# A change to a kernel

A Trainium2 kernel in raw Bass. Each change is traced through the code before it is run; then its result is given, and at the end why.

## The inputs

From the reference program:

~~~python
kernel_name = 'mk_seq_preln_d2_jaxref_r4_515e0a'
~~~

The reference program's inputs, by name, type and shape:

~~~text
L0_attn_x: float32 [4, 1024, 256]
L0_attn_W_in: float32 [256, 1024]
L0_attn_W_A: float32 [512, 16]
L0_attn_W_B: float32 [512, 16]
L0_attn_W_C: float32 [512, 16]
L0_attn_W_out: float32 [512, 256]
L0_attn_norm_w: float32 [512]
L0_ffn_gate_w: float32 [8, 256]
L0_ffn_gate_b: float32 [8]
L0_ffn_w1: float32 [8, 256, 512]
L0_ffn_b1: float32 [8, 512]
L0_ffn_w2: float32 [8, 512, 256]
L0_ffn_b2: float32 [8, 256]
L1_attn_W_qkv: float32 [768, 256]
L1_attn_W_o: float32 [256, 256]
L1_ffn_Wr: float32 [256, 16]
L1_ffn_Wg: float32 [16, 256, 128]
L1_ffn_Wu: float32 [16, 256, 128]
L1_ffn_Wd: float32 [16, 128, 256]
L1_ffn_Sg: float32 [256, 256]
L1_ffn_Su: float32 [256, 256]
L1_ffn_Sd: float32 [256, 256]
~~~

## The kernel

This version passes the check below. Parts that the changes do not touch are left out, as marked.

~~~python
import concourse.bass as bass
from concourse import mybir
from contextlib import ExitStack
FP32 = mybir.dt.float32
FP32R = mybir.dt.float32r
BF16 = mybir.dt.bfloat16
U32 = mybir.dt.uint32
ALU = mybir.AluOpType
ACT = mybir.ActivationFunctionType
AXX = mybir.AxisListType.X
P = 128
H = P // 2
BATCH, SEQ, DM = 4, 1024, 256
TOK = BATCH * SEQ
NT = TOK // P
TPB = SEQ // P
# ... lines 17 to 32 left out
    def wait(self):
        self.eng.wait_ge(self.sem, self.base + self.k)
# ... lines 35 to 42 left out
def wait(eng, sem, value):
    if not isinstance(value, int) or value > 0:
        eng.wait_ge(sem, value)
# ... lines 46 to 65 left out
def constants(nc, sb, sem):
# ... lines 67 to 81 left out
    with nc.Block() as block:
        @block.gpsimd
        def _(pool):
# ... lines 85 to 101 left out
            nc.gpsimd.tensor_scalar(neg_mid0[0:32, :], neg_tri[0:32, :], 1.0, None, ALU.add).then_inc(made, 1)
            for p0, p1 in ((0, 32), (32, 64), (64, 96)):
                nc.gpsimd.tensor_scalar(neg_mid1[p0:p1, H:P], neg_tri[p0:p1, H:P], 1.0, None, ALU.add).then_inc(made, 1)
# ... lines 105 to 112 left out
def front(nc, sb, pb, sem, c, x_in, w_in_dram, w_abc_dram, w_out_dram, norm_w_dram, x1_dram, w_gate_dram, gate_b_dram,
          gathered, kept, E, fetch):
    ident, mhalf, one, neg_one, causal4 = c["ident"], c["mhalf"], c["one"], c["neg_one"], c["causal4"]
    B4, C = BATCH, TPB
# ... lines 117 to 219 left out
    (ln_steps, var_ready, rstd_ready, xn_ready, tx_done, xnt_ready, xz_done, sig_ready, gated_ready, xi_ready, xit_done,
     xit_ready, abc_done, abc_ready) = (sem("p_" + n) for n in (
        "ln_steps", "var_ready", "rstd_ready", "xn_ready", "tx_done", "xnt_ready", "xz_done", "sig_ready", "gated_ready",
        "xi_ready", "xit_done", "xit_ready", "abc_done", "abc_ready"))
    (clipped, ea_ready, cum_done, exps_ready, bx_ready, bxt_done, bxt_ready, c0_done, c0_ready, c1_done, c1_ready, cp_done,
     cp_ready, s_done, scores_ready, y_done, ys_ready, sq_ready, sq_summed, o_done, ms_ready, rms_ready, x1_ready, st_done,
     state_ready) = (sem("p_" + n) for n in (
        "clipped", "ea_ready", "cum_done", "exps_ready", "bx_ready", "bxt_done", "bxt_ready", "c0_done", "c0_ready",
        "c1_done", "c1_ready", "cp_done", "cp_ready", "s_done", "scores_ready", "y_done", "ys_ready", "sq_ready",
        "sq_summed", "o_done", "ms_ready", "rms_ready", "x1_ready", "st_done", "state_ready"))
    (r_ln_steps, r_var_ready, r_rstd_ready, r_xn_ready, rt_done, r_xnt_ready, logits_done, logits_taken, soft_steps,
     shifted_ready, exp_ready, top_steps, both_ready, rank_done, row_ready, place_steps, pos_ready, kept_ready, list_steps,
     list_ready, padded) = (sem("p_" + n) for n in (
        "r_ln_steps", "r_var_ready", "r_rstd_ready", "r_xn_ready", "rt_done", "r_xnt_ready", "logits_done", "logits_taken",
        "soft_steps", "shifted_ready", "exp_ready", "top_steps", "both_ready", "rank_done", "row_ready", "place_steps",
# ... lines 235 to 242 left out
    def of_chunk(tile, ch):
        return tile[:].rearrange("p (b k) i -> p b k i", k=C)[:, :, ch, :]
    def live(ch):
        return 0 <= ch < C
    with nc.Block() as block:
        @block.sync
        def _(sp):
# ... lines 250 to 267 left out
            for ch in range(C):
                store(ch)
                if ch + 3 < C:
# ... lines 271 to 275 left out
            for s in range(2):
                sp.wait_ge(x1_stored[s], 16 * (C // 2))
            sp.wait_ge(padded, 32 * E)
        @block.gpsimd
        def _(pool):
# ... lines 281 to 286 left out
            def gate(k, b):
                n = B4 * k + b
                pool.wait_ge(gated_ready, n + 1)
                pool.wait_ge(sig_ready, 2 * n + 2)
                nc.gpsimd.tensor_tensor(xi[:, k % 2, b, :], xi[:, k % 2, b, :], sig_z[:, n % 2, :],
                                        ALU.mult).then_inc(xi_ready, 1)
# ... lines 293 to 315 left out
            for k in range(C + 3):
                q, r, u = k - 1, k - 2, k - 3
                if live(k):
                    gate(k, 0)
                if live(r):
                    rsqrt_x1(r)
                if live(k):
                    gate(k, 1)
                    gate(k, 2)
# ... lines 325 to 330 left out
                if live(k):
                    gate(k, 3)
# ... lines 333 to 344 left out
            for s in range(2):
                pool.wait_ge(scattered[s], 32 * B4 * (C // 2))
        @block.vector
        def _(dve):
# ... lines 349 to 353 left out
            def measure_x(k):
# ... lines 355 to 362 left out
                nc.vector.tensor_scalar(var_eps[:], mean_var[:, :, 1], LN_EPS, None, ALU.add).then_inc(var_ready, 1)
            def normalise_x(k, b):
                if b == 0:
                    dve.wait_ge(rstd_ready, k + 1)
                wait(dve, tx_done, B4 * (k - 1) + b + 1)
                nc.vector.tensor_scalar(xn[:, b, :], x_t[:, k % 3, b, :], mean_var[:, b, 0:1], rstd[:, b:b + 1],
                                        ALU.subtract, ALU.mult).then_inc(xn_ready, 1)
            def gate(k, b):
                n = B4 * k + b
                dve.wait_ge(sig_ready, 2 * n + 1)
                wait(dve, st_done, k - 1)
                nc.vector.tensor_tensor(xi[:, k % 2, b, :], ps_h[0][:], sig_a[:, n % 2, :], ALU.mult).then_inc(gated_ready, 1)
            def clip(q):
                dve.wait_ge(abc_ready, B4 * (q + 1))
                wait(dve, ea_ready, q)
                nc.vector.tensor_scalar(a_clip[:], abc[:, q % 2, :, 0:NS], -5.0, 0.0, ALU.max, ALU.min).then_inc(clipped, 1)
            def operands(q):
                dve.wait_ge(exps_ready, 3 * q + 2)
# ... lines 381 to 398 left out
            def mean_square(q, b):
# ... lines 400 to 402 left out
                nc.vector.tensor_scalar(ms[:, n % 2:n % 2 + 1], ps_o[:, DM:DM + 1], 1.0 / DI, RMS_EPS, ALU.mult,
                                        ALU.add).then_inc(ms_ready, 1)
            def add(q, b):
                n = B4 * q + b
                dve.wait_ge(rms_ready, n + 1)
                if b == 0:
                    wait(dve, x1_stored[q % 2], 16 * (q // 2))
                nc.vector.scalar_tensor_tensor(out=x1[:, q % 2, b, :], in0=ps_o[:, 0:DM], scalar=rms[:, n % 2:n % 2 + 1],
                                               in1=x_t[:, q % 3, b, :], op0=ALU.mult, op1=ALU.add).then_inc(x1_ready, 1)
            def update_state(q):
                dve.wait_ge(st_done, q + 1)
                nc.vector.scalar_tensor_tensor(out=state[:], in0=state[:], scalar=decay[:, q % 2:q % 2 + 1],
                                               in1=ps_s[:].rearrange("p b t -> p (b t)"), op0=ALU.mult,
                                               op1=ALU.add).then_inc(state_ready, 1)
            def measure_x1(r):
# ... lines 418 to 425 left out
                nc.vector.tensor_scalar(r_var_eps[:], r_mean_var[:, :, 1], LN_EPS, None, ALU.add).then_inc(r_var_ready, 1)
            def normalise_x1(r):
                dve.wait_ge(r_rstd_ready, r + 1)
                wait(dve, scattered[r % 2], 32 * B4 * (r // 2))
                for b in range(B4):
                    last = nc.vector.tensor_scalar(r_xn[:, r % 2, b, :], x1[:, r % 2, b, :], r_mean_var[:, b, 0:1],
                                                   r_rstd[:, b:b + 1], ALU.subtract, ALU.mult)
                last.then_inc(r_xn_ready, 1)
            def soften(r):
                soft_chain.at(r)
                dve.wait_ge(logits_done, r + 1)
                nc.vector.tensor_tensor(logits[:], ps_logits, gate_b[:].unsqueeze(1).broadcast_to([P, B4, E]),
                                        ALU.add).then_inc(logits_taken, 1)
                dve.wait_ge(logits_taken, r + 1)
# ... lines 440 to 443 left out
            def choose(u):
# ... lines 445 to 457 left out
                nc.vector.tensor_copy(of_chunk(best_all, u), best_f[:]).then_inc(kept_ready, 1)
                top_chain.link(nc.vector.tensor_tensor(hot[:].rearrange("p b i e -> p (b i) e"),
                                                       experts[:].unsqueeze(1).broadcast_to([P, 2 * B4, E]),
                                                       best_f[:].rearrange("p b i -> p (b i)").unsqueeze(2).broadcast_to([P, 2 * B4, E]),
                                                       ALU.is_equal))
                wait(dve, rank_done, u)
                nc.vector.tensor_tensor(both[:, 0:B4], hot[:, :, 0, :], hot[:, :, 1, :], ALU.add).then_inc(both_ready, 1)
            def place(u):
                place_chain.at(u)
                dve.wait_ge(rank_done, u + 1)
                wait(dve, row_ready, 2 * u)
                nc.vector.tensor_tensor(row[:], free_row[:].unsqueeze(1).broadcast_to([P, B4, E]),
                                        ps_rank[:, 0:B4 * E].rearrange("p (b e) -> p b e", e=E), ALU.add).then_inc(row_ready, 1)
                dve.wait_ge(row_ready, 2 * u + 1)
                nc.vector.tensor_tensor(free_row[:], free_row[:], ps_rank[:, B4 * E:(B4 + 1) * E], ALU.add).then_inc(row_ready, 1)
                place_chain.link(nc.vector.tensor_tensor(hot_row[:], hot[:], row[:].unsqueeze(2).broadcast_to([P, B4, 2, E]), ALU.mult))
                place_chain.link(nc.vector.reduce_sum(pos_f[:], hot_row[:], AXX))
                wait(dve, scattered[u % 2], 32 * B4 * (u // 2))
                nc.vector.tensor_copy(pos[:, u % 2], pos_f[:]).then_inc(pos_ready, 1)
                nc.vector.tensor_copy(of_chunk(pos_f_all, u), pos_f[:]).then_inc(kept_ready, 1)
            measure_x(0)
            for b in range(B4):
                normalise_x(0, b)
            dve.wait_ge(w_out_loaded, 32)
            for j in range(KI):
                nc.vector.tensor_scalar(w_out[:, j, :], w_out[:, j, :], norm_w[:, j:j + 1], None, ALU.mult).then_inc(w_steps, 1)
            dve.wait_ge(zeroed, 8)
            dve.wait_ge(set_up, 10)
            dve.wait_ge(w_gate_loaded, 32)
            for k in range(C + 3):
                q, r, u = k - 1, k - 2, k - 3
                if live(q):
                    operands(q)
                if live(q - 1) and live(q):
                    update_state(q - 1)
                if live(k):
                    gate(k, 0)
                if live(r):
                    measure_x1(r)
                if live(k):
# ... lines 498 to 534 stand in the diff
                if live(q):
                    add(q, 2)
                if live(r):
                    soften(r)
                if live(q):
                    mean_square(q, 3)
                    add(q, 3)
            chain = Chain(dve, list_steps, 19)
            chain.at(0)
            dve.wait_ge(row_ready, 2 * C)
            dve.wait_ge(kept_ready, 3 * C)
            nc.vector.tensor_copy(pad_row[:], free_row[0:1, :]).then_inc(list_ready, 1)
            chain.link(nc.vector.tensor_tensor(count[:], free_row[:], region[:], ALU.subtract))
            chain.link(nc.vector.tensor_scalar(count_i[:], count[:], float(P - 1), None, ALU.add))
            chain.link(nc.vector.tensor_scalar(count_i[:], count_i[:], P.bit_length() - 1, None, ALU.logical_shift_right))
            chain.link(nc.vector.tensor_copy(n_tiles[:], count_i[:]))
            chain.link(nc.vector.tensor_tensor_scan(end[:], one_e[:], n_tiles[:], 0.0, ALU.mult, ALU.add))
            chain.link(nc.vector.tensor_tensor(passed, index[:].unsqueeze(2).broadcast_to([1, n_list, E]),
                                               end[0:1].unsqueeze(1).broadcast_to([1, n_list, E]), ALU.is_ge))
            chain.link(nc.vector.reduce_sum(which[:], passed, AXX))
            chain.link(nc.vector.tensor_tensor(passed_n, passed, n_tiles[0:1].unsqueeze(1).broadcast_to([1, n_list, E]), ALU.mult))
            chain.link(nc.vector.reduce_sum(start, passed_n, AXX))
            chain.link(nc.vector.tensor_tensor(start, index[:], start, ALU.subtract))
            chain.link(nc.vector.tensor_scalar(start, start, float(P), None, ALU.mult))
            chain.link(nc.vector.scalar_tensor_tensor(out=first_row, in0=which[:], scalar=float(CAP), in1=start,
                                                      op0=ALU.mult, op1=ALU.add))
            nc.vector.tensor_scalar(tile_list[0:1, 0, :], which[:], float(E - 1), None, ALU.min).then_inc(list_ready, 1)
            nc.vector.tensor_copy(tile_list[0:1, 1, :], first_row).then_inc(list_ready, 1)
            chain.link(nc.vector.tensor_tensor(moved[:], end[:], n_tiles[:], ALU.subtract))
            chain.link(nc.vector.tensor_scalar(moved[:], moved[:], float(P), None, ALU.mult))
            chain.link(nc.vector.tensor_tensor(moved[:], moved[:], region[:], ALU.subtract))
            chain.link(nc.vector.tensor_tensor(hot_all, experts[:].unsqueeze(1).broadcast_to([P, 2 * NT, E]),
                                               best_all[:].rearrange("p t i -> p (t i)").unsqueeze(2).broadcast_to([P, 2 * NT, E]),
                                               ALU.is_equal))
            chain.link(nc.vector.tensor_tensor(hot_all, hot_all, moved[:].unsqueeze(1).broadcast_to([P, 2 * NT, E]), ALU.mult))
            chain.link(nc.vector.reduce_sum(shift[:].rearrange("p t i -> p (t i)"), hot_all, AXX))
            chain.link(nc.vector.tensor_tensor(shift[:], shift[:], pos_f_all[:], ALU.add))
            nc.vector.tensor_copy(pos_all[:], shift[:]).then_inc(list_ready, 1)
            dve.wait_ge(list_ready, 4)
        @block.scalar
        def _(act):
            def copy_x(k, b):
                n = B4 * k + b
                act.wait_ge(tx_done, n + 1)
                wait(act, xz_done, 2 * (n - 1))
                nc.scalar.activation(xnt[:, n % 2], ps_ta[:, 0:KD, :], ACT.Copy).then_inc(xnt_ready, 1)
            def gate_a(k, b):
                n = B4 * k + b
                act.wait_ge(xz_done, 2 * n + 1)
# ... lines 584 to 590 left out
            def copy_xi(k, b):
                n = B4 * k + b
                act.wait_ge(xit_done, n + 1)
                wait(act, abc_done, n - 1)
                nc.scalar.activation(xit[:, n % 2], ps_ta[:], ACT.Copy).then_inc(xit_ready, 1)
            def copy_abc(k, b):
                n = B4 * k + b
                act.wait_ge(abc_done, n + 1)
                wait(act, bx_ready, 5 * (k - 1))
                nc.scalar.activation(abc[:, k % 2, b, :], ps_abc, ACT.Copy).then_inc(abc_ready, 1)
# ... lines 601 to 608 left out
            def exp_sums(q):
# ... lines 610 to 612 left out
                nc.scalar.activation(e_inv[:].rearrange("p b n -> p (b n)"), ps_cum[:, 0:S4], ACT.Exp,
                                     scale=-1.0).then_inc(exps_ready, 1)
                nc.scalar.activation(e_all[:].rearrange("p i b n -> p (i b n)"), ps_cum[:, S4:5 * S4],
                                     ACT.Exp).then_inc(exps_ready, 1)
                nc.scalar.activation(decay[:, q % 2:q % 2 + 1], ps_cum[:, 5 * S4:5 * S4 + 1], ACT.Exp).then_inc(exps_ready, 1)
# ... lines 618 to 633 left out
                act.wait_ge(y_done, n + 1)
                wait(act, o_done, n - 1)
                nc.scalar.activation(ys[:, n % 2], ps_y[:], ACT.Copy).then_inc(ys_ready, 1)
                act.wait_ge(ys_ready, n + 1)
                wait(act, sq_summed, n)
                nc.scalar.activation(sq[:], ys[:, n % 2], ACT.Square).then_inc(sq_ready, 1)
            def copy_x1(r, kd):
                act.wait_ge(rt_done, 2 * r + kd + 1)
                wait(act, logits_done, r)
                nc.scalar.activation(r_xnt[:, kd], ps_tb[:], ACT.Copy).then_inc(r_xnt_ready, 1)
            act.wait_ge(x_loaded[0], 16)
            act.wait_ge(w_in_loaded, 16)
            fetch(act)
            copy_x(0, 0)
            for k in range(C + 3):
                q, r = k - 1, k - 2
                if live(k):
                    gate_a(k, 0)
                if live(q):
                    copy_bxt(q)
                if live(k):
                    copy_x(k, 1)
                    gate_z(k, 0)
                if live(q):
                    copy_c0(q)
                if live(k):
                    gate_a(k, 1)
                if live(q):
                    copy_c1(q)
                if live(k):
                    gate_z(k, 1)
                    copy_xi(k, 0)
                if live(q):
                    copy_cp(q)
                if live(k):
                    copy_x(k, 2)
                    copy_abc(k, 0)
                    gate_a(k, 2)
                if live(q):
                    take(q, 0)
                if live(k):
# ... lines 675 to 684 stand in the diff
                if live(q):
# ... lines 686 to 700 stand in the diff
                    copy_x(k + 1, 0)
                if live(r):
                    soften(r)
                if live(k):
                    exp_sums(k)
        @block.tensor
        def _(pe):
            def turn_x(k, b):
                n = B4 * k + b
                pe.wait_ge(xn_ready, n + 1)
                if b == 0:
                    wait(pe, xit_ready, n)
                elif b == 1:
                    pe.wait_ge(xnt_ready, n)
                else:
                    pe.wait_ge(xit_ready, n - 1)
                for j in range(KD):
                    last = nc.tensor.transpose(ps_ta[:, j, :], xn[:, b, j * P:(j + 1) * P], ident[:])
                last.then_inc(tx_done, 1)
            def go_in(k, b, h):
                n = B4 * k + b
                if h == 0:
                    pe.wait_ge(xnt_ready, n + 1)
                    wait(pe, gated_ready, n)
                else:
                    wait(pe, sig_ready, 2 * n)
                for j in range(KD):
                    last = nc.tensor.matmul(ps_h[h][:], xnt[:, n % 2, j, :], w_in[:, j, h * DI:(h + 1) * DI],
                                            start=(j == 0), stop=(j == KD - 1))
                last.then_inc(xz_done, 1)
            def turn_xi(k, b):
                n = B4 * k + b
                pe.wait_ge(xi_ready, n + 1)
                if b < B4 - 1:
                    pe.wait_ge(xnt_ready, n + 2)
                else:
                    pe.wait_ge(xit_ready, n)
                for j in range(KI):
                    last = nc.tensor.transpose(ps_ta[:, j, :], xi[:, k % 2, b, j * P:(j + 1) * P], ident[:])
                last.then_inc(xit_done, 1)
            def states(k, b):
                n = B4 * k + b
                pe.wait_ge(xit_ready, n + 1)
                if b == 0:
                    wait(pe, exps_ready, 3 * k)
                elif b == 2 and live(k - 3):
                    pe.wait_ge(row_ready, 2 * (k - 2))
                else:
                    pe.wait_ge(abc_ready, n)
                for j in range(KI):
                    last = nc.tensor.matmul(ps_abc, xit[:, n % 2, j, :], w_abc[:, j, :], start=(j == 0), stop=(j == KI - 1))
                last.then_inc(abc_done, 1)
            def cumulate(q):
                pe.wait_ge(ea_ready, q + 1)
                wait(pe, logits_taken, q - 1)
                for i, m in enumerate(("neg_own", "neg_mid0", "neg_mid1", "neg_suf", "neg_tri")):
                    nc.tensor.matmul(ps_cum[:, i * S4:(i + 1) * S4], c[m][:], ea[:, :, 0:NS], start=True, stop=True)
                nc.tensor.matmul(ps_cum[:, 5 * S4:5 * S4 + 1], ea[:].rearrange("p b n -> p (b n)"), neg_one[:],
                                 start=True, stop=True).then_inc(cum_done, 1)
            def turn_bx(q):
                pe.wait_ge(bx_ready, 5 * q + 1)
                if q >= 2:
                    pe.wait_ge(r_xnt_ready, 2 * (q - 1))
# ... lines 764 to 780 left out
                nc.tensor.matmul(ps_s[0:H], bxt[:, 0:H], c0t[:], start=True, stop=True)
                pe.wait_ge(c1_ready, q + 1)
                nc.tensor.matmul(ps_s[H:P, :, H:P], bxt[:, H:P], c1t[:], start=True, stop=True).then_inc(s_done, 1)
            def turn_cp(q):
                pe.wait_ge(bx_ready, 5 * q + 4)
                for b in range(B4):
                    last = nc.tensor.transpose(ps_tb[:, b, :], masked(diag["p"], b), ident[:])
                last.then_inc(cp_done, 1)
            def scan(q, b):
                n = B4 * q + b
                if b == 0:
                    pe.wait_ge(scores_ready, 2 * q + 2)
                    pe.wait_ge(cp_ready, q + 1)
                wait(pe, ys_ready, n)
                for j in range(KI):
                    d = slice(j * P, (j + 1) * P)
                    nc.tensor.matmul(ps_y[:, j, :], xi[:, q % 2, b, d], scores[:, b, :], start=True, stop=False)
                    last = nc.tensor.matmul(ps_y[:, j, :], state[:, d], cpt[:, b, :], start=False, stop=True)
                last.then_inc(y_done, 1)
            def go_out(q, b):
                n = B4 * q + b
                pe.wait_ge(ys_ready, n + 1)
                wait(pe, x1_ready, n)
                for j in range(KI):
                    nc.tensor.matmul(ps_o[:, 0:DM], ys[:, n % 2, j, :], w_out[:, j, :], start=(j == 0), stop=(j == KI - 1))
                pe.wait_ge(sq_summed, n + 1)
                nc.tensor.matmul(ps_o[:, DM:DM + 1], sq_sum[:, n % 2, :], one[:], start=True, stop=True).then_inc(o_done, 1)
            def new_state(q):
                pe.wait_ge(bx_ready, 5 * q + 5)
                for b in range(B4):
                    last = nc.tensor.matmul(ps_s[b * NP:(b + 1) * NP].rearrange("p b t -> p (b t)"), bsm[:, b, :],
                                            xi[:, q % 2, b, :], start=True, stop=True)
                last.then_inc(st_done, 1)
            def turn_x1(r, kd):
                pe.wait_ge(r_xn_ready, r + 1)
                if kd == 1:
                    pe.wait_ge(r_xnt_ready, 2 * r + 1)
                elif live(r + 1):
                    pe.wait_ge(cp_ready, r + 2)
                else:
                    pe.wait_ge(r_xnt_ready, 2 * r)
# ... lines 822 to 845 stand in the diff
                for j in range(1, B4 + 1):
                    last = nc.tensor.matmul(ps_rank[:, j * E:], all_ones[:], tiles[:, 0:(B4 + 1 - j) * E], start=False, stop=(j == B4))
                last.then_inc(rank_done, 1)
            pe.wait_ge(w_in_loaded, 16)
            turn_x(0, 0)
            for k in range(C + 3):
                q, r, u = k - 1, k - 2, k - 3
                if live(k):
                    go_in(k, 0, 0)
                if live(q):
                    turn_bx(q)
                if live(k):
                    turn_x(k, 1)
                    go_in(k, 0, 1)
                if live(q):
                    turn_c0(q)
                if live(k):
                    go_in(k, 1, 0)
                if live(q):
                    turn_c1(q)
                if live(k):
                    go_in(k, 1, 1)
                    turn_xi(k, 0)
                if live(q):
                    score(q)
                    turn_cp(q)
                if live(k):
                    turn_x(k, 2)
                    if k == 0:
                        pe.wait_ge(w_abc_loaded, 16)
                    states(k, 0)
                    go_in(k, 2, 0)
                if live(q):
                    if q == 0:
                        pe.wait_ge(w_steps, KI)
                    scan(q, 0)
                if live(k):
# ... lines 883 to 920 stand in the diff
                    go_out(q, 3)
                if live(k):
                    cumulate(k)
                if live(q + 1) and live(q):
                    new_state(q)
def route(nc, sb, pb, sem, c, name, E, x_dram, xn_dram, gathered, w_gate_dram, gate_b_dram, kept, attn=None, fetch=None):
    ident, mhalf, ones_row = c["ident"], c["mhalf"], c["ones_row"]
    pos_all, prob_all, tile_list = kept["pos"], kept["prob"], kept["tiles"]
    n_list = 2 * NT + E
    biased = gate_b_dram is not None
    w_gate = sb(name + "w_gate", [P, KD, E])
    gate_b = sb(name + "gate_b", [1, E])
    x_t = sb(name + "x_t", [P, 2, G, DM])
    stats = sb(name + "stats", [P, G, 6])
    mean_var = sb(name + "mean_var", [P, G, 2])
    var_eps = sb(name + "var_eps", [P, G])
    rstd = sb(name + "rstd", [P, G])
    xn = sb(name + "xn", [P, 2, G, DM])
    xs = sb(name + "xs", [P, 2, G, DM])
    xnt = sb(name + "xnt", [P, KD, G * P])
    top = sb(name + "top", [P, G])
    shifted = sb(name + "shifted", [P, G, E])
    expd = sb(name + "expd", [P, G, E])
    total = sb(name + "total", [P, G])
    inv = sb(name + "inv", [P, G])
    probs = sb(name + "probs", [P, G, E])
    best = sb(name + "best", [P, G, 8])
    best_at = sb(name + "best_at", [P, G, 8], U32)
    best_f = sb(name + "best_f", [P, G, 2])
    hot = sb(name + "hot", [P, 2, G, 2, E])
    both = sb(name + "both", [P, 2, G, E], BF16)
    free_row = sb(name + "free_row", [P, E])
    row = sb(name + "row", [P, G, E])
    hot_row = sb(name + "hot_row", [P, G, 2, E])
    pos_f = sb(name + "pos_f", [P, G, 2])
    pos = sb(name + "pos", [P, 2, G, 2], U32)
    experts = sb(name + "experts", [P, E])
    zeros = sb(name + "zeros", [P, DM])
    before = sb(name + "before", [P, P], BF16)
    all_ones = sb(name + "all_ones", [P, P], BF16)
    region = sb(name + "region", [P, E])
    count = sb(name + "count", [P, E])
    count_i = sb(name + "count_i", [P, E], U32)
    n_tiles = sb(name + "n_tiles", [P, E])
    one_e = sb(name + "one_e", [P, E])
    end = sb(name + "end", [P, E])
# ... lines 967 to 991 left out
    (scaled_ready, wo_done, x_ready, ln_steps, var_ready, rstd_ready, xn_ready, xnt_done, xnt_ready,
     logits_done, shifted_ready, exp_ready, top_steps, both_ready, rank_done, row_ready, place_steps, pos_ready,
     kept_ready, xs_ready, list_steps, list_ready) = (sem(name + n) for n in (
        "scaled_ready", "wo_done", "x_ready", "ln_steps", "var_ready", "rstd_ready", "xn_ready",
        "xnt_done", "xnt_ready", "logits_done", "shifted_ready", "exp_ready", "top_steps", "both_ready", "rank_done",
        "row_ready", "place_steps", "pos_ready", "kept_ready", "xs_ready", "list_steps", "list_ready"))
# ... lines 998 to 1003 left out
    with nc.Block() as block:
# ... lines 1005 to 1073 left out
        def _(dve):
# ... lines 1075 to 1082 left out
            def normalise(g, k, s):
                if attn:
                    dve.wait_ge(wo_done, g + 1)
                    wait(dve, x_stored[s], 16 * k)
                    nc.vector.tensor_tensor(x_t[:, s], res[:, s], ps_wo[:], ALU.add).then_inc(x_ready, 1)
# ... lines 1088 to 1097 left out
                nc.vector.tensor_scalar(var_eps[:], mean_var[:, :, 1], LN_EPS, None, ALU.add).then_inc(var_ready, 1)
# ... lines 1099 to 1106 left out
            def choose(g, k, s):
                top_chain.at(g)
                dve.wait_ge(logits_done, g + 1)
# ... lines 1110 to 1130 left out
                nc.vector.tensor_tensor(both[:, s], hot[:, s, :, 0, :], hot[:, s, :, 1, :], ALU.add).then_inc(both_ready, 1)
            def place(g, k, s):
                place_chain.at(g)
                dve.wait_ge(rank_done, g + 1)
                wait(dve, row_ready, 2 * g)
                nc.vector.tensor_tensor(row[:], free_row[:].unsqueeze(1).broadcast_to([P, G, E]), ps_rank[:, 0:G, :],
                                        ALU.add).then_inc(row_ready, 1)
                dve.wait_ge(row_ready, 2 * g + 1)
                nc.vector.tensor_tensor(free_row[:], free_row[:], ps_rank[:, G, :], ALU.add).then_inc(row_ready, 1)
                place_chain.link(nc.vector.tensor_tensor(hot_row[:], hot[:, s], row[:].unsqueeze(2).broadcast_to([P, G, 2, E]), ALU.mult))
                place_chain.link(nc.vector.reduce_sum(pos_f[:], hot_row[:], AXX))
                wait(dve, scattered[s], 32 * G * k)
                nc.vector.tensor_copy(pos[:, s], pos_f[:]).then_inc(pos_ready, 1)
                nc.vector.tensor_copy(pos_f_all[:, bass.ts(g, G), :], pos_f[:]).then_inc(kept_ready, 1)
            dve.wait_ge(set_up, 9)
            pipeline(dve, NG, [nothing, scale, normalise, nothing, choose, place], order=(5, 4, 2, 1))
            chain = Chain(dve, list_steps, 19)
            chain.at(0)
            dve.wait_ge(row_ready, 2 * NG)
# ... lines 1150 to 1152 left out
            chain.link(nc.vector.tensor_scalar(count_i[:], count[:], float(P - 1), None, ALU.add))
            chain.link(nc.vector.tensor_scalar(count_i[:], count_i[:], P.bit_length() - 1, None, ALU.logical_shift_right))
            chain.link(nc.vector.tensor_copy(n_tiles[:], count_i[:]))
            chain.link(nc.vector.tensor_tensor_scan(end[:], one_e[:], n_tiles[:], 0.0, ALU.mult, ALU.add))
# ... lines 1157 to 1163 left out
            chain.link(nc.vector.scalar_tensor_tensor(out=first_row[:], in0=which[:], scalar=float(CAP), in1=start[:],
                                                      op0=ALU.mult, op1=ALU.add))
# ... lines 1166 to 1175 left out
            chain.link(nc.vector.tensor_tensor(shift[:], shift[:], pos_f_all[:], ALU.add))
# ... lines 1177 to 1179 left out
        def _(pe):
# ... lines 1181 to 1191 left out
            def gate(g, k, s):
                pe.wait_ge(xn_ready, g + 1)
                wait(pe, xnt_ready, g)
                for kd in range(KD):
                    for j in range(G):
                        last = nc.tensor.transpose(ps_xnt[:, kd, j * P:(j + 1) * P], xn[:, s, j, kd * P:(kd + 1) * P], ident[:])
                last.then_inc(xnt_done, 1)
                pe.wait_ge(xnt_ready, g + 1)
                wait(pe, shifted_ready, g)
                for j in range(G):
                    for kd in range(KD):
                        last = nc.tensor.matmul(ps_logits[:, j, :], xnt[:, kd, j * P:(j + 1) * P], w_gate[:, kd, :],
                                                start=(kd == 0), stop=(kd == KD - 1 and not biased))
                    if biased:
                        last = nc.tensor.matmul(ps_logits[:, j, :], ones_row[:], gate_b[:], start=False, stop=True)
                last.then_inc(logits_done, 1)
            def rank(g, k, s):
                pe.wait_ge(both_ready, g + 1)
                wait(pe, row_ready, 2 * g)
                for j in range(G + 1):
                    for i in range(min(j + 1, G)):
                        last = nc.tensor.matmul(ps_rank[:, j, :], before[:] if i == j else all_ones[:], both[:, s, i, :],
                                                start=(i == 0), stop=(i == min(j, G - 1)))
                last.then_inc(rank_done, 1)
            pipeline(pe, NG, [nothing, attend, nothing, gate, rank], order=(3, 4, 1))
        @block.scalar
        def _(act):
# ... lines 1219 to 1221 left out
            def gate(g, k, s):
                act.wait_ge(xnt_done, g + 1)
                wait(act, logits_done, g)
                nc.scalar.activation(xnt[:], ps_xnt[:], ACT.Copy).then_inc(xnt_ready, 1)
# ... lines 1226 to 1230 left out
            pipeline(act, NG, [nothing, nothing, nothing, gate, soften], order=(4, 3))
RING = 4
def run_experts(nc, sb, pb, sem, c, name, E, gathered, outputs, kept, up, down, weights):
# ... lines 1234 to 1258 left out
    with nc.Block() as block:
# ... lines 1260 to 1302 left out
        def _(dve):
            def hide(t, k, s):
# ... lines 1305 to 1308 left out
                if relu:
                    nc.vector.tensor_tensor(h[:, s % 2, :], ps_h[s % 2][:], b_up[:, bass.ts(e, width)], ALU.add).then_inc(h_ready, 1)
# ... lines 1311 to 1315 left out
            def finish(t, k, s):
# ... lines 1317 to 1320 left out
                if b_down is not None:
                    nc.vector.tensor_tensor(y[:, s, :], ps_y[:], b_down[:, bass.ts(e, DM)], ALU.add).then_inc(y_ready, 1)
# ... lines 1323 to 1347 left out
def project_qkv(nc, sb, pb, sem, c, x_dram, outputs, kept, sum_dram, w_qkv_dram, rope_dram, qkt_dram, v_dram):
# ... lines 1349 to 1391 left out
    def live(g):
        return 0 <= g < groups
    with nc.Block() as block:
# ... lines 1395 to 1433 left out
        def _(pool):
# ... lines 1435 to 1444 left out
            def add_turned(g, which):
# ... lines 1446 to 1449 left out
                nc.gpsimd.tensor_tensor(qk[:, 2 * which + 1, :], by[:, which, 2, :], by[:, which, 3, :], ALU.add).then_inc(sum_ready, 1)
# ... lines 1451 to 1460 left out
        def _(dve):
# ... lines 1462 to 1465 left out
            def add_experts(g):
# ... lines 1467 to 1471 left out
                for j in range(J):
                    nc.vector.scalar_tensor_tensor(out=part[:, j, :], in0=ye[:, s, j, 0, :], scalar=prob[:, J * g + j, 0:1],
                                                   in1=x_t[:, s, j, :], op0=ALU.mult, op1=ALU.add).then_inc(part_ready, 1)
                for j in range(J):
                    dve.wait_ge(part_ready, J * g + j + 1)
                    nc.vector.scalar_tensor_tensor(out=x2[:, s, j, :], in0=ye[:, s, j, 1, :], scalar=prob[:, J * g + j, 1:2],
                                                   in1=part[:, j, :], op0=ALU.mult, op1=ALU.add).then_inc(x2_ready, 1)
# ... lines 1479 to 1485 left out
                nc.vector.tensor_scalar(var_eps[:], mean_var[:, :, 1], LN_EPS, None, ALU.add).then_inc(var_ready, 1)
# ... lines 1487 to 1588 left out
def attention(nc, sb, pb, sem, c, qkt_dram, v_dram, heads_dram):
# ... lines 1590 to 1617 left out
    chunks, place, diagonals = [], {}, []
    for n, together in enumerate(order):
        pieces, col = [], 0
        for kc, h in together:
            q0, width = region[kc, h]
            pieces.append((kc, q0, col, width))
            place[kc, h] = (n, n * STC + col, q0)
# ... lines 1625 to 1649 left out
    def live(p):
        return 0 <= p < pairs
    with nc.Block() as block:
# ... lines 1653 to 1761 left out
        def _(pe):
# ... lines 1763 to 1788 left out
            def average(p, r):
# ... lines 1790 to 1793 left out
                pe.wait_ge(exp_ready, NX * p + max(NST * head + place[kc, q0 // STC][0] + 1 for head, kc, q0, *_ in steps))
# ... lines 1795 to 1797 left out
                for g, (head, kc, q0, width, col) in enumerate(steps):
                    _, at, first = place[kc, q0 // STC]
# ... lines 1800 to 1812 left out
            for tick in range(pairs + 3):
                for i in range(NX):
                    if live(tick - 2):
                        chunk(tick - 2, i)
                    elif tick < 2 and i < NU:
# ... lines 1818 to 1826 left out
def finish(nc, sb, pb, sem, c, x_dram, xn_dram, outputs, kept, sg_dram, su_dram, sd_dram, out_dram):
# ... lines 1828 to 1856 left out
    with nc.Block() as block:
# ... lines 1858 to 1887 left out
        def _(dve):
            def add_routed(t, k, s):
# ... lines 1890 to 1892 left out
                nc.vector.scalar_tensor_tensor(out=one_more[:, s, :], in0=ye[0][:, s, :], scalar=prob[:, s, 0:1], in1=x_t[:, s, :],
                                               op0=ALU.mult, op1=ALU.add).then_inc(sum_steps, 1)
                dve.wait_ge(sum_steps, t + 1)
                nc.vector.scalar_tensor_tensor(out=routed[:, s, :], in0=ye[1][:, s, :], scalar=prob[:, s, 1:2], in1=one_more[:, s, :],
                                               op0=ALU.mult, op1=ALU.add).then_inc(routed_ready, 1)
            def gate(t, k, s):
                dve.wait_ge(sig_ready, t + 1)
                nc.vector.tensor_tensor(gated[:, s, :], ps_h[s][:, 0:FS], sig[:, s, :], ALU.mult).then_inc(gated_ready, 1)
                dve.wait_ge(gated_ready, t + 1)
                wait(dve, ht_done, t - 1)
                nc.vector.tensor_tensor(h[:, s, :], ps_h[s][:, FS:2 * FS], gated[:, s, :], ALU.mult).then_inc(h_ready, 1)
            def add_shared(t, k, s):
# ... lines 1905 to 1907 left out
                nc.vector.tensor_tensor(y[:, s, :], routed[:, s, :], ps_y[:], ALU.add).then_inc(y_ready, 1)
            pipeline(dve, NT, [nothing, nothing, gate, add_routed, add_shared], order=(4, 3, 2))
# ... lines 1910 to 2077 left out
~~~

## The check

Each version is built for the chip and then run in the instruction-level simulator with its race detector on. The run must end, and the outputs must be finite and agree with the reference within bounds. A version can fail by a data race, a semaphore race, a deadlock, NaN or inf, wrong values, a read of memory that it has not written, or a refusal by the build. The simulator fills memory that was never written with NaN and refuses most reads of bytes that still belong to an earlier tile.

## Change 1, to the kernel above

~~~diff
--- before.py
+++ after.py
@@ -498,37 +498,38 @@
                     gate(k, 1)
                 if live(q):
                     keep_scores(q)
+                if live(r):
+                    normalise_x1(r)
+                if live(k):
+                    gate(k, 2)
                 if live(u):
                     choose(u)
-                if live(k):
-                    gate(k, 2)
-                if live(r):
-                    normalise_x1(r)
                 if live(q):
                     sum_squares(q, 0)
                 if live(k + 1):
                     measure_x(k + 1)
                 if live(q):
                     sum_squares(q, 1)
-                if live(u):
-                    place(u)
+                if live(k + 1):
+                    normalise_x(k + 1, 0)
                 if live(q):
                     mean_square(q, 0)
                 if live(k + 1):
-                    normalise_x(k + 1, 0)
                     normalise_x(k + 1, 1)
+                if live(k):
+                    gate(k, 3)
                 if live(q):
                     add(q, 0)
-                if live(k):
-                    gate(k, 3)
                 if live(k + 1):
                     normalise_x(k + 1, 2)
                     normalise_x(k + 1, 3)
+                if live(u):
+                    place(u)
                 if live(q):
                     sum_squares(q, 2)
                     mean_square(q, 1)
+                    add(q, 1)
                     sum_squares(q, 3)
-                    add(q, 1)
                     mean_square(q, 2)
                 if live(k):
                     clip(k)
@@ -675,10 +676,15 @@
                     copy_xi(k, 1)
                     gate_z(k, 2)
                     copy_x(k, 3)
+                if live(r):
+                    copy_x1(r, 0)
                 if live(q):
                     take(q, 1)
                 if live(k):
                     copy_abc(k, 1)
+                if live(r):
+                    copy_x1(r, 1)
+                if live(k):
                     gate_a(k, 3)
                     copy_xi(k, 2)
                     gate_z(k, 3)
@@ -686,15 +692,10 @@
                     take(q, 2)
                 if live(k):
                     copy_abc(k, 2)
-                if live(r):
-                    copy_x1(r, 0)
                 if live(q):
                     take(q, 3)
                 if live(k):
                     copy_xi(k, 3)
-                if live(r):
-                    copy_x1(r, 1)
-                if live(k):
                     copy_abc(k, 3)
                     exp_a(k)
                 if live(k + 1):
@@ -822,24 +823,30 @@
                 for b in range(B4):
                     last = nc.tensor.transpose(ps_tb[:, b, :], r_xn[:, r % 2, b, kd * P:(kd + 1) * P], ident[:])
                 last.then_inc(rt_done, 1)
-            def weigh(r):
-                pe.wait_ge(r_xnt_ready, 2 * r + 2)
-                if live(r + 2):
+            def weigh(r, half):
+                if half == 0:
+                    pe.wait_ge(r_xnt_ready, 2 * r + 2)
+                    if live(r + 2):
+                        pe.wait_ge(abc_ready, B4 * (r + 2) + 2)
+                    elif r + 2 == C:
+                        pe.wait_ge(exps_ready, 3 * C)
+                    else:
+                        pe.wait_ge(row_ready, 2 * r)
+                elif live(r + 2):
                     pe.wait_ge(abc_ready, B4 * (r + 3))
                 else:
-                    pe.wait_ge(row_ready, 2 * r)
-                for b in range(B4):
+                    wait(pe, row_ready, 2 * r)
+                for b in range(half * 2, half * 2 + 2):
                     for kd in range(KD):
                         last = nc.tensor.matmul(ps_logits[:, b, :], r_xnt[:, kd, b, :], w_gate[:, kd, :],
                                                 start=(kd == 0), stop=(kd == KD - 1))
-                last.then_inc(logits_done, 1)
+                if half == 1:
+                    last.then_inc(logits_done, 1)
             def rank(u):
                 pe.wait_ge(both_ready, u + 1)
                 if live(u + 3):
                     pe.wait_ge(abc_ready, B4 * (u + 3) + 2)
-                elif u + 3 == C:
-                    pe.wait_ge(exps_ready, 3 * C)
-                else:
+                elif u + 3 > C:
                     pe.wait_ge(logits_taken, u + 1)
                 tiles = both[:].rearrange("p b e -> p (b e)")
                 nc.tensor.matmul(ps_rank, earlier[:], tiles, start=True, stop=False)
@@ -883,38 +890,39 @@
                     turn_xi(k, 1)
                     go_in(k, 2, 1)
                     turn_x(k, 3)
+                if live(r):
+                    turn_x1(r, 0)
                 if live(q):
                     scan(q, 1)
                 if live(k):
                     states(k, 1)
-                if live(u):
-                    rank(u)
                 if live(q):
                     go_out(q, 0)
+                if live(r):
+                    turn_x1(r, 1)
                 if live(k):
                     go_in(k, 3, 0)
                     turn_xi(k, 2)
                     go_in(k, 3, 1)
+                if live(r):
+                    weigh(r, 0)
+                if live(u):
+                    rank(u)
                 if live(q):
                     scan(q, 2)
                 if live(k):
                     states(k, 2)
                 if live(q):
                     go_out(q, 1)
-                if live(r):
-                    turn_x1(r, 0)
-                if live(q):
                     scan(q, 3)
                 if live(k):
                     turn_xi(k, 3)
-                if live(r):
-                    turn_x1(r, 1)
                 if live(q):
                     go_out(q, 2)
                 if live(k):
                     states(k, 3)
                 if live(r):
-                    weigh(r)
+                    weigh(r, 1)
                 if live(k + 1):
                     turn_x(k + 1, 0)
                 if live(q):
~~~

### Trace

1. The hunks, in order.
- DVE tick: `normalise_x1(r)` goes before `gate(k, 2)` and `choose(u)`. `place(u)` moves down past `add(q, 0)`, `gate(k, 3)` and the `normalise_x(k + 1, ...)` calls. `add(q, 1)` goes before `sum_squares(q, 3)`. Touched: r_xn, xi, xn, x1, ps_rank, ps_o; r_xn_ready, gated_ready, row_ready, pos_ready, x1_ready.
- ACT tick: `copy_x1(r, 0)` goes before `take(q, 1)`, and `copy_x1(r, 1)` before `gate_a(k, 3)`. Touched: ps_tb, r_xnt, r_xnt_ready.
- PE `weigh` becomes two halves of two batches each, with new waits on abc_ready, exps_ready and row_ready. Only half 1 increments logits_done.
- PE `rank` loses its exps_ready wait at u + 3 == C.
- PE tick: `turn_x1` goes earlier, `weigh(r, 0)` stands directly before `rank(u)`, and `weigh(r, 1)` stays late.

2. Sizes: TPB = 1024 // 128 = 8, so C = 8. Ticks run k = 0..10, with q = k-1, r = k-2, u = k-3.

3. Does the earlier `normalise_x1(r)` wait on anything later? It needs `r_rstd_ready, r + 1`. Pool runs `rsqrt_x1(r)` after `gate(k, 0)` and before `gate(k, 1)`. DVE has issued `gate(k, 0)` and `measure_x1(r)` ahead of it. Scattered counts 32 * B4 * (r // 2) belong to older chunks. No cycle appears.

4. Does ps_tb stay ordered? `turn_x1(r, 0)` waits `cp_ready, r + 2`, which is copy_cp(q) of this tick, and ACT issues that before `copy_x(k, 2)`. `turn_x1(r, 1)` waits `r_xnt_ready, 2 * r + 1`. At k = 4 (r = 2) these are cp_ready 4 and r_xnt_ready 5. The next `turn_bx(q)` waits `r_xnt_ready, 2 * (q - 1)`, at k = 5 equal to 6, which is both copies of r = 2. The bank's writes stay behind its reads. `copy_x1` also waits `logits_done, r`, supplied by `weigh(r - 1, 1)` one tick earlier.

5. Can ACT and PE block each other around `copy_x1(r, 1)`? PE order is states(k,1), go_out(q,0), turn_x1(r,1), go_in(k,3,0). ACT order is take(q,1), copy_abc(k,1), copy_x1(r,1), gate_a(k,3). go_out(q,0) needs sq_summed 4q+1, from DVE sum_squares(q,0), which precedes sum_squares(q,1), and x1_ready 4q from the previous tick. Both are available, so this section advances.

6. DVE `gate(k, 3)` now stands before `add(q, 0)` and `place(u)`. Its sig_ready comes from gate_a(k,3), fed by go_in(k,3,0), which needs gated_ready 4k+3 from `gate(k, 2)`. That is earlier on DVE. `go_out(q, 1)` needs x1_ready 4q+1 from `add(q, 0)`, and that does not depend on place. `add(q, 1)` moved up reads ps_o after its own rms_ready; `sum_squares(q, 3)` depends on take(q,3), not on it. The body of sum_squares is left out, so its exact waits are not visible.

7. The bank of ps_abc, ps_logits and ps_rank: is each reader done before the next writer at a middle tick, k = 5 (r = 3, u = 2)? `weigh(3, 0)` waits abc_ready 4*5+2 = 22, so copies of states(5,0) and states(5,1) are complete. The earlier DVE reader place(1) was covered by states(4,2), which waits row_ready 2*(4-2) = 4. soften(2), the previous logits reader, was covered by cumulate(4), which waits logits_taken 3. `rank(2)` waits abc_ready 22 as well. states(5,2) waits row_ready 6, which is place(2), whose rank is already issued. `weigh(3, 1)` waits abc_ready 24. Ordering holds. Between the halves, rank and states put `start=True` matmuls nearby. The Trainium skill's PSUM page says such a start clears written-bits, not data, and half 0's groups are complete, so values survive if columns are disjoint. The column layout is left out.

8. Tick k = 8 (r = 6, u = 5): is removing rank's exps_ready wait covered? `weigh(6, 0)` takes `elif r + 2 == C` and waits exps_ready 24. ACT supplies that with exp_sums(7) at the end of tick 7, after cumulate(7). `rank(5)` follows on the same PE queue, with the wait already passed. `weigh(6, 1)` waits row_ready 12, which is place(0) to place(5) at two each. rank(5) precedes it on PE, so it is met.

9. Tick k = 9 (r = 7, u = 6): `live(r)` holds, since 7 < 8, and u is live. PE reaches `weigh(7, 0)`. `live(r + 2)` tests 9 and is false; `r + 2 == C` tests 9 == 8 and is false. The else branch executes `pe.wait_ge(row_ready, 2 * r)`, which is row_ready >= 14. Who supplies 14? In `place(u)` there are exactly two row_ready increments, agreeing with the final `row_ready, 2 * C`. place(0) to place(5) give 12. Counts 13 and 14 must come from place(6).

10. Can place(6) run before `weigh(7, 0)` passes? It begins `dve.wait_ge(rank_done, u + 1)`, so rank_done >= 7. The seventh rank_done increment is the `last.then_inc(rank_done, 1)` of `rank(6)`. In the new PE tick, `if live(r): weigh(r, 0)` precedes `if live(u): rank(u)`. PE's sequencer sits at the row_ready wait and never issues rank(6). Could place(6) have been released some other way? No: rank_done is 6 after rank(5), and the late `weigh(r, 1)` is further down the queue. Before the change `rank(u)` stood above `weigh(r)`, which made the same value 14 attainable; the reorder turns it into a cycle.

11. Does control reach that cycle? Before it in tick 9, PE runs turn_x1(7, 0) and turn_x1(7, 1). With live(8) false, the first waits r_xnt_ready 14, complete from r = 6, and the second waits 15, from ACT copy_x1(7, 0). r_xnt_ready then reaches 16. PE is then stopped at row_ready 12 against 14; DVE stops at place(6) on rank_done 6 against 7. Timing has no influence on either count.

12. Weighing: the cycle is PE `weigh(7, 0)` → row_ready 14 → DVE place(6) → rank_done 7 → PE rank(6), behind weigh(7, 0). It is certain on every schedule. The logits column layout is a lesser possibility that could only yield wrong values at a compare that is never reached. The traced ticks up to 8 show no unordered access. The forecast is a deadlock in tick 9.

Verdict before the run: it deadlocks (chance of passing: 2 in 100).

### Result

The version deadlocked.

~~~text
DeadlockException: Deadlock detected!
simulate(): machine quiescent with 21 timeline(s) still parked — deadlock:
  Core 0: DVE waits for PE, PE waits for DVE.
  The program has branches, so an instruction said to be still to come may never run.
  Core 0: DVE is stuck at I-1754 (EventSemaphore, just before kernel.py:469): p_rank_done (Sem176) is 6 and must be >= 7. PE I-4542 (Matmult, kernel.py:854) would add 1, but comes 9 instructions after I-4532, where PE is stuck; 1 more instruction would add to it.
  Core 0: PE is stuck at I-4532 (Matmult, kernel.py:841): p_row_ready (Sem177) is 12 and must be >= 14. DVE I-1755 (TensorTensor, kernel.py:469) would add 1, but comes 1 instruction after I-1754, where DVE is stuck; 3 more instructions would add to it.
  Core 0: ACT is stuck at I-2732 (EventSemaphore, just before kernel.py:609): p_shifted_ready (Sem172) is 7 and must be >= 8. DVE I-1771 (TensorTensor, kernel.py:442) would add 1, but comes 11 instructions after I-1754, where DVE is stuck.
  Core 0: PL is stuck at I-620 (RegisterMove, just before kernel.py:302): p_pos_ready (Sem179) is 6 and must be >= 7. DVE I-1763 (TensorCopy, kernel.py:476) would add 1, but comes 6 instructions af
~~~

## Trying a fix

Steps 9 and 10 found it: PE's `p_row_ready` 12 against 14 is `weigh(7, 0)`, and DVE's `p_rank_done` 6 against 7 is `place(6)`. The wait must instead cover the last unguarded bank reader, `soften(6)`: `logits_taken` 7. `place(5)` is already covered by `weigh(6, 1)`.

~~~diff
--- before.py
+++ after.py
@@ -832,5 +832,5 @@
                         pe.wait_ge(exps_ready, 3 * C)
                     else:
-                        pe.wait_ge(row_ready, 2 * r)
+                        pe.wait_ge(logits_taken, r)
                 elif live(r + 2):
                     pe.wait_ge(abc_ready, B4 * (r + 3))
~~~

The branch runs only for r = 7. `soften(6)` supplies `logits_taken` 7 in tick 8, after `weigh(6, 1)`, so `rank(6)` can issue and release `place(6)`. `weigh(7, 1)` still waits for `row_ready` 14, now reachable, before writing again. `rank(7)` needs `logits_taken` 8 from `soften(7)`, which follows. The residual risk is a race in the bank, whose column layout is left out, or a fault that the deadlock hid; both look small. Chance of passing: 90 in 100.

The patched version passed the check.

The run confirms that tick 9 now gets through and that the simulator finds no race in the bank; the patched version was not run on a chip. The patch cures the fault: PE still waits for a reader of the bank, now one that can finish. Half 0 stays ahead of `rank(u)` and half 1 behind it, so no part of the change is given up. That `ps_abc`, `ps_logits` and `ps_rank` share a bank is inferred from their waits, since their allocation is left out. At u = 6 the `logits_taken` wait in `rank(u)` now repeats it, without harm.

## Why change 1 failed

The deciding rule is in the code: a wait must not need an increment that depends on work later in the same queue. In the passing kernel the same wait stood in `weigh(r)`, but `rank(u)` came earlier in the tick, and its own `pe.wait_ge(logits_taken, u + 1)` came before it. By the counts in the code, a chip would hang too (not run).

The trace in hindsight. The forecast was right. Steps 9 and 10 decided it and hold, and step 11 showed that the earlier `r_xnt_ready` waits of tick 9 are met. The result settles the stopping point and both counts. Step 6 rested partly on the left-out body of `sum_squares`, and step 5 took sq_summed from that left-out body too. Step 7 left the column layout of ps_logits and ps_rank open; the deadlock does not settle it. The patched version keeps the two halves around `rank(u)` and passed, which shows for the simulator only that the values survive.

To carry over. When a block is split or moved ahead of another on the same in-order queue, take every wait in it, on every branch, find the instruction that supplies the last count, and check that neither it nor anything it depends on, through any queue, lies behind the wait in that queue.
